# A change to a kernel

A Trainium2 kernel in raw Bass. Each change is traced through the code before it is run; then its result is given, and at the end why.

## The inputs

From the reference program:

~~~python
kernel_name = 'mk_adj_ffn_d2_adj_256_c34b57'
~~~

The reference program's inputs, by name, type and shape:

~~~text
x: float32 [3327, 256]
adj: float32 [3327, 3327]
L0_gnn_W: float32 [256, 256]
L0_ffn_Wg: float32 [8, 256]
L0_ffn_bg: float32 [8]
L0_ffn_W1: float32 [8, 1024, 256]
L0_ffn_b1: float32 [8, 1024]
L0_ffn_W2: float32 [8, 256, 1024]
L0_ffn_b2: float32 [8, 256]
L1_gnn_W: float32 [256, 256]
L1_gnn_b: float32 [256]
L1_ffn_ln_w: float32 [256]
L1_ffn_ln_b: float32 [256]
L1_ffn_W: float32 [256, 256]
L1_ffn_b: float32 [256]
~~~

## The kernel

This version passes the check below. Parts that the changes do not touch are left out, as marked.

~~~python
from contextlib import ExitStack
import concourse.bass as bass
from concourse import mybir
F32 = mybir.dt.float32
F32R = mybir.dt.float32r
U32 = mybir.dt.uint32
I32 = mybir.dt.int32
ALU = mybir.AluOpType
ACT = mybir.ActivationFunctionType
AX = mybir.AxisListType
P = 128
N = 3327
NT = (N + P - 1) // P
NPAD = NT * P
LAST = N - (NT - 1) * P
D = 256
KD = D // P
E = 8
# ... lines 19 to 22 left out
PT = 3
PANEL = PT * P
PANELS = NT // PT
LT = NT - PANELS * PT
LPANEL = LT * P
CT = 2
# ... lines 29 to 31 left out
TW = 256
REG = ((N + TW - 1) // TW + 1) * TW
TILES = (2 * N + E * (TW - 1)) // TW
# ... lines 35 to 40 stand in the diff
        self.ones = sb("ones", [P, P])
        self.negones = sb("negones", [P, P])
        self.before = sb("before", [P, P])
        self.valid = sb("valid", [P, P])
        self.mhalf = sb("mhalf", [P, NT])
# ... lines 46 to 58 stand in the diff
def tensors(nc, stack):
    def sb(name, shape, dt=F32):
        return stack.enter_context(nc.sbuf_tensor(name, shape, dt))
    def ps(name, shape, dt=F32):
        return stack.enter_context(nc.psum_tensor(name, shape, dt))
    return sb, ps
def semaphores(nc, stack, tag):
    held = []
    def clear():
        nc.clear_and_free_semaphores(held)
        nc.all_engine_barrier()
    stack.callback(clear)
    def sem(name):
        held.append(nc.alloc_semaphore(f"{tag}_{name}"))
        return held[-1]
    return sem
def constants_block(nc, g):
    with ExitStack() as ctx:
        sem = semaphores(nc, ctx, "const")
        filled = sem("filled")
        block = ctx.enter_context(nc.Block())
        @block.gpsimd
        def _(pool):
# ... lines 82 to 84 left out
            pool.memset(g.mhalf[:], -0.5).then_inc(filled, 1)
            pool.wait_ge(filled, 1)
            pool.affine_select(out=g.ident[:], in_=g.ident[:], compare_op=ALU.not_equal, fill=1.0, base=0,
                               pattern=[[-1, P]], channel_multiplier=1)
            pool.affine_select(out=g.before[:], in_=g.ones[:], compare_op=ALU.is_gt, fill=0.0, base=0,
                               pattern=[[1, P]], channel_multiplier=-1)
# ... lines 91 to 97 stand in the diff
        ring = sb("deg_ring", [P, CHUNKS, CW])
        part = sb("deg_part", [P, 3, PANEL])
        colsum = sb("deg_colsum", [P, NPAD])
# ... lines 101 to 104 left out
        rstd = sb("sup_rstd", [P, NT])
# ... lines 106 to 111 left out
        has = sb("sup_has", [P, NT])
        root = sb("sup_root", [P, NT])
# ... lines 114 to 119 stand in the diff
        parts_done = sem("parts_done")
        colsum_done = sem("colsum_done")
        dchain = sem("dchain")
        stats_done, norm_done = sem("stats_done"), sem("norm_done")
        pchain = sem("pchain")
        xn_done, tr_done, xnT_done, mm_done, sup_done = (sem(n) for n in ("xn", "tr", "xnT", "mm", "sup"))
        deg_mm, deg_done, dinv_done = (sem(n) for n in ("degmm", "deg", "dinv"))
        GROUPS = [(0, 4), (4, 8), (8, CHUNKS)]
        group_of = [next(k for k, (a, b) in enumerate(GROUPS) if a <= c < b) for c in range(CHUNKS)]
        block = ctx.enter_context(nc.Block())
        @block.sync
        def _(sp):
            sp.dma_start(g.x[:], x_in.rearrange("(t p) d -> p t d", p=P)).then_inc(x_loaded, 16)
            sp.dma_start(w[:], w0.rearrange("(k p) n -> p k n", p=P)).then_inc(w_loaded, 16)
            with sp.Fori(0, PANELS) as p:
                for c in range(CHUNKS):
                    if c in (a for a, _ in GROUPS):
                        sp.wait_ge(chunks_used, p * 3 + group_of[c] + 1)
                    sp.dma_start(ring[:, c, :], adjt[bass.ds((p * CHUNKS + c) * P, P), :]).then_inc(chunk_loaded[c], 16)
            for c in range(CHUNKS):
# ... lines 140 to 145 stand in the diff
            dve.sem_inc(chunks_used, 3)
            dve.sem_inc(colsum_done, 1)
            dve.wait_ge(x_loaded, 16)
            for t in range(NT):
                dve.bn_stats(stats[:, t, :], g.x[:, t, :]).then_inc(dchain, 1)
            chain.n = NT
            dve.wait_ge(dchain, NT)
            for t in range(NT):
# ... lines 154 to 159 stand in the diff
                        dve.wait_ge(colsum_done, p + 1)
# ... lines 161 to 163 left out
                    dve.tensor_reduce(part[:, k, :], blocks, AX.X, ALU.add).then_inc(chunks_used, 1)
                dve.wait_ge(chunks_used, p * 3 + 6)
                dve.tensor_reduce(colsum[:, bass.ds(p * PANEL, PANEL)], part[:].rearrange("p k i -> p i k"),
                                  AX.X, ALU.add).then_inc(colsum_done, 1)
# ... lines 168 to 174 left out
            dve.tensor_reduce(colsum[:, PANELS * PANEL:NPAD], part[:, :, 0:LPANEL].rearrange("p k i -> p i k"),
                              AX.X, ALU.add).then_inc(colsum_done, 1)
# ... lines 177 to 181 left out
            dve.tensor_tensor(g.dinv1[:], root[:], has[:], ALU.mult)
# ... lines 183 to 188 stand in the diff
            pool.tensor_scalar(negshift[:], shift[:], -1.0, 0.0, ALU.mult, ALU.add).then_inc(norm_done, 1)
            pool.wait_ge(deg_done, 1)
            pool.tensor_tensor(g.dinv0[:], deg[:], g.mhalf[:, 0:NT], ALU.pow).then_inc(dinv_done, 1)
            pool.tensor_tensor(root[:], degc[:], g.mhalf[:, 0:NT], ALU.pow).then_inc(dinv_done, 1)
# ... lines 193 to 209 left out
        def _(pe):
# ... lines 211 to 224 left out
            pe.wait_ge(colsum_done, PANELS + 2)
# ... lines 226 to 232 stand in the diff
        sh = sb(f"{tag}_sh", [P, NT, D], F32R)
# ... lines 234 to 241 left out
        stats = sb(f"{tag}_stats", [P, PT, 6])
        mv = sb(f"{tag}_mv", [P, PT, 2])
        veps = sb(f"{tag}_veps", [P, PT])
# ... lines 245 to 250 stand in the diff
        s_done, sh_done, sl_done = sem("s"), sem("sh"), sem("sl")
        hi_done, lo_done, mm_done = sem("hi"), sem("lo"), sem("mm")
        evicted, tr_done, add_done, act_done, x_done = (sem(n) for n in ("evicted", "tr", "add", "act", "x"))
# ... lines 254 to 259 stand in the diff
                panel(p, p)
            with eng.Fori(0, (PANELS - 2) // 2) as i:
                for m in (2, 3):
# ... lines 263 to 268 stand in the diff
            return (m * CHUNKS + c) % 2
        def rows(p, m):
# ... lines 271 to 280 stand in the diff
                        row = (p * CHUNKS + c) * P
                        src = adjt[row:row + P, :] if isinstance(p, int) else adjt[bass.ds(row, P), :]
# ... lines 283 to 291 stand in the diff
                               ACT.Copy).then_inc(sh_done, 1)
            def evict(p, m):
                act.wait_ge(mm_done, p * CHUNKS)
                if m >= 2:
                    act.wait_ge(tr_done, p - 1)
                w = width(m - 1)
                for d in range(KD):
                    last = act.activation(out_t[:, d, 0:w], acc[(m - 1) % 2][d][:, 0:w], ACT.Copy)
                last.then_inc(evicted, 1)
            def scale(p, m):
                n, _ = rows(p, m)
                act.wait_ge(add_done, p)
                act.wait_ge(dscale_done, p)
                if m >= 2:
                    act.wait_ge(x_done, p - 1)
                for t in range(n):
                    last = act.activation(delta[:, t, :], plus_s[:, t, :], ACT.Relu if relu else ACT.Copy,
                                          scale=dscale[:, t:t + 1])
                last.then_inc(act_done, 1)
            def normalise(p, m):
# ... lines 312 to 322 stand in the diff
                for c in range(CHUNKS):
# ... lines 324 to 327 left out
                    act.activation(hi[:, parity(m, c), 0:w], raw[:, c, 0:w], ACT.Copy).then_inc(hi_done, 1)
                    if m == 0 and c + 1 < CHUNKS:
                        round_s(c + 1)
                    if m >= 1 and c == 1:
# ... lines 332 to 343 stand in the diff
            def scale_s(c):
                for t in range(c * CT, (c + 1) * CT):
                    if column_scale is None:
# ... lines 347 to 351 left out
            def rest_of_s(c):
                tiles = slice(c * CT, (c + 1) * CT)
# ... lines 354 to 356 left out
            def add_s(p, m):
                n, tiles = rows(p, m)
                if m >= 2:
                    dve.wait_ge(act_done, p - 1)
                dve.tensor_copy(dscale[:, 0:n], dinv[:, tiles]).then_inc(dscale_done, 1)
                dve.wait_ge(tr_done, p)
                if m == 1:
                    dve.wait_ge(s_done, CHUNKS)
                dve.tensor_tensor(plus_s[:, 0:n, :], psT[:, 0:n, 0:D], s_row[:, tiles, :], ALU.add).then_inc(add_done, 1)
            def add_to_x(p, m):
                n, tiles = rows(p, m)
                dve.wait_ge(act_done, p)
                dve.tensor_tensor(g.x[:, tiles, :], g.x[:, tiles, :], delta[:, 0:n, :], ALU.add).then_inc(x_done, 1)
# ... lines 370 to 379 left out
            def aggregate(p, m):
                n, _ = rows(p, m)
                if m >= 2:
                    dve.wait_ge(shift_done, p - 1)
                wait_apart(dve, st_done, p, passed)
# ... lines 385 to 390 stand in the diff
                    scale_s(1)
                    rest_of_s(0)
                for c in range(CHUNKS):
                    w = CT * width(m)
                    dve.wait_ge(hi_done, p * CHUNKS + (c + 1))
                    dve.tensor_tensor(lo[:, parity(m, c), 0:w], raw[:, c, 0:w],
                                      hi[:, parity(m, c), 0:w].bitcast(F32), ALU.subtract).then_inc(lo_done, 1)
# ... lines 398 to 401 left out
                    if m >= 1:
# ... lines 403 to 417 stand in the diff
                if m >= 2:
                    pool.wait_ge(hn_done, p - 1)
                pool.wait_ge(eps_done, p)
                pool.tensor_tensor(rstd[:, 0:n], veps[:, 0:n], g.mhalf[:, 0:n], ALU.pow).then_inc(rstd_done, 1)
                pool.wait_ge(rstd_done, p)
# ... lines 423 to 429 stand in the diff
                n, _ = rows(p, m)
# ... lines 431 to 440 stand in the diff
                    if m >= 2 and c == 0:
# ... lines 442 to 446 left out
                    for q in range(CT):
                        j = c * CT + q
                        cols = slice(q * w, (q + 1) * w)
                        for d in range(KD):
                            fs = slice(d * P, (d + 1) * P)
                            for k, (s, a) in enumerate(((sh, hi), (sh, lo), (sl, hi))):
# ... lines 453 to 643 stand in the diff
        sem = semaphores(nc, ctx, "moe")
        HALF = TW // P
# ... lines 646 to 655 left out
        meta = sb("moe_meta", [P, 2, HALF, 2], U32)
# ... lines 657 to 663 left out
        zero = sb("moe_zero", [(ROWS - NPAD) // 4, D])
# ... lines 665 to 689 left out
        passed = sem("passed")
        pairs = HB // 2
        DCH = NCH - len(POOL_CH)
        block = ctx.enter_context(nc.Block())
# ... lines 694 to 913 left out
        sb, ps = tensors(nc, ctx)
        sem = semaphores(nc, ctx, "std")
# ... lines 916 to 920 left out
        rstd = sb("std_rstd", [P, NT])
# ... lines 922 to 933 left out
        psT = [ps(f"std_psT{k}", [P, KD, P]) for k in range(2)]
# ... lines 935 to 940 left out
        dchain, stats_done, pchain, norm_done = sem("dchain"), sem("stats"), sem("pchain"), sem("norm")
        xn_done, tr_done, xnT_done, mm_done, z_done = (sem(n) for n in ("xn", "tr", "xnT", "mm", "z"))
        sum_done, mean_done, zc_done, sq_done, var_mm = (sem(n) for n in ("sum", "mean", "zc", "sq", "varmm"))
        var_done, root_done, diag_done, bc_done = (sem(n) for n in ("var", "root", "diag", "bc"))
        block = ctx.enter_context(nc.Block())
        FIRST = NT // 2
        @block.sync
        def _(sp):
            rows = x_rows[0:NPAD, :].rearrange("(t p) d -> p t d", p=P)
            sp.dma_start(g.x[:, 0:FIRST, :], rows[:, 0:FIRST, :]).then_inc(x_loaded[0], 16)
            sp.dma_start(g.x[:, FIRST:NT, :], rows[:, FIRST:NT, :]).then_inc(x_loaded[1], 16)
            sp.dma_start(w[:], w1.rearrange("(k p) n -> p k n", p=P)).then_inc(w_loaded, 16)
            sp.dma_start(b[:], b1).then_inc(w_loaded, 16)
# ... lines 954 to 985 left out
        def _(pool):
            chain = Chain(pool, pchain)
            pool.wait_ge(stats_done, 1)
            chain(pool.tensor_tensor(rstd[:], veps[:], g.mhalf[:, 0:NT], ALU.pow))
            chain(pool.tensor_tensor(shift[:], mv[:, :, 0], rstd[:], ALU.mult))
            pool.tensor_scalar(negshift[:], shift[:], -1.0, 0.0, ALU.mult, ALU.add).then_inc(norm_done, 1)
            pool.wait_ge(var_done, 1)
            pool.tensor_tensor(std[:], var[:], half[:], ALU.pow).then_inc(root_done, 1)
# ... lines 994 to 1048 left out
def steps_block(nc, g, wt_in, lw_in, lb_in, b_in, h0, out):
    with ExitStack() as ctx:
        sb, ps = tensors(nc, ctx)
        sem = semaphores(nc, ctx, "ffn")
        Q = 2
        G = NT // Q
        W = Q * D
        BODY = 4
        R = 4
# ... lines 1058 to 1074 left out
        rstd = sb("ffn_rstd", [P, NT])
# ... lines 1076 to 1079 left out
        psT = [ps(f"ffn_psT{k}", [P, Q * KD, P]) for k in range(R)]
        psH = [ps(f"ffn_psH{k}", [P, W]) for k in range(R)]
        psW = psT[0][:, 0:Q, :]
        loaded, wprep, delta_done, w_ready = sem("loaded"), sem("wprep"), sem("delta"), sem("w_ready")
# ... lines 1084 to 1088 left out
        summed, stored = sem("summed"), sem("stored")
        passed = sem("passed")
# ... lines 1091 to 1093 left out
        block = ctx.enter_context(nc.Block())
        def run(eng, slot):
            for n in range(2 * G):
                slot(n, n, lambda k: k // 2)
            with eng.Fori(0, (STEPS - 2) // BODY) as i:
                for k in range(BODY * G):
                    slot(i * (BODY * G) + (2 * G + k), 2 * G + k, lambda m: i * (BODY * G // 2) + m // 2)
            for n in range(STEPS * G, END + NORM):
                slot(n, n, lambda k: k // 2)
# ... lines 1103 to 1271 left out
def two_layer_graph_network(nc, x, adjt, adjl, w0, wg, bg, wall, eb1, eb2, w1, b1, ffw, lw, lb, fb, out):
    xn_rows = nc.dram_tensor("xn_rows", (ROWS, D), F32, kind="Internal").ap()
    x_rows = nc.dram_tensor("x_rows", (ROWS, D), F32, kind="Internal").ap()
    table = nc.dram_tensor("slot_table", (SLOTS, 2), U32, kind="Internal").ap()
    with ExitStack() as ctx:
        sb, _ = tensors(nc, ctx)
        g = Shared(sb)
        sched = sb("sched", [1, 2, TILES + 1], I32)
        constants_block(nc, g)
# ... lines 1281 to 1290 stand in the diff
            s_row = sb1("l1_s", [P, NT, D])
            h0 = sb1("l1_h0", [P, NT, D])
            column_scale = sb1("l1_column_scale", [P, D])
# ... lines 1294 to 1327 left out
~~~

## The check

Each version is built for the chip and then run in the instruction-level simulator with its race detector on. The run must end, and the outputs must be finite and agree with the reference within bounds. A version can fail by a data race, a semaphore race, a deadlock, NaN or inf, wrong values, a read of memory that it has not written, or a refusal by the build. The simulator fills memory that was never written with NaN and refuses most reads of bytes that still belong to an earlier tile. The race detector takes semaphore waits and drains, with what follows from them, as order. Queue order serves between TensorE's matmuls and transposes, except in the row-tile case below; on another engine it does not order a compute instruction's write after an earlier compute instruction's read, whatever the distance. It also counts as data races, when nothing orders them, two engines on one PSUM bank and 32-partition quadrant, reads included; two matmuls from different row tiles of one tiling mode into one bank and quadrant; and two Pool instructions in which different Q7 cores both read or both write the same 16 partitions, the cores being counted from each operand's start partition. A wait on an engine's compute instruction covers its earlier compute instructions. Most reads of SBUF or PSUM bytes last written under another tensor's name are refused, padding included.

## Change 1, to the kernel above

~~~diff
--- before.py
+++ after.py
@@ -35,6 +35,7 @@
 SLOTS = E * REG + (TILES + 1) * TW
 ROWS = NPAD + TW
 KMAX = (N + TW - 1) // TW
+INITP = SLOTS // (2 * TW)
 class Shared:
     def __init__(self, sb):
         self.ident = sb("ident", [P, P])
@@ -46,13 +47,31 @@
         self.dinv0 = sb("dinv0", [P, NT])
         self.dinv1 = sb("dinv1", [P, NT])
         self.x = sb("x", [P, NT, D])
+class Routing:
+    def __init__(self, sb, wg, bg, xn_rows, x_rows, table, sched):
+        self.wg, self.bg, self.xn_rows, self.x_rows, self.table, self.sched = wg, bg, xn_rows, x_rows, table, sched
+        self.wg_sb = sb("rt_wg", [P, KD, E])
+        self.bg_sb = sb("rt_bg", [1, E])
+        self.rev_i = sb("rt_rev_i", [P, E], I32)
+        self.rev = sb("rt_rev", [P, E])
+        self.reg_i = sb("rt_reg_i", [P, E], I32)
+        self.reg = sb("rt_reg", [P, E])
+        self.k_i = sb("rt_k_i", [P, KMAX], I32)
+        self.kf = sb("rt_k", [P, KMAX])
+        self.t_i = sb("rt_t_i", [P, TILES + 1], I32)
+        self.tf = sb("rt_t", [P, TILES + 1])
+        self.token = sb("rt_token", [P, NT], U32)
+        self.free = sb("rt_free", [P, PT + 1, E])
 class Chain:
-    def __init__(self, eng, sem):
-        self.eng, self.sem, self.n = eng, sem, 0
+    def __init__(self, eng, sem, passed=None):
+        self.eng, self.sem, self.n, self.passed = eng, sem, 0, passed
     def __call__(self, ins):
-        self.n += 1
+        self.n = self.n + 1
         ins.then_inc(self.sem, 1)
-        self.eng.wait_ge(self.sem, self.n)
+        if self.passed is None:
+            self.eng.wait_ge(self.sem, self.n)
+        else:
+            wait_apart(self.eng, self.sem, self.n, self.passed)
 def wait_apart(eng, sem, value, passed):
     eng.wait_ge(sem, value)
     eng.sem_inc(passed, 1)
@@ -91,7 +110,7 @@
             pool.affine_select(out=g.valid[:], in_=g.ones[:], compare_op=ALU.is_ge, fill=0.0, base=LAST - 1,
                                pattern=[[0, P]], channel_multiplier=-1).then_inc(filled, 1)
             pool.wait_ge(filled, 2)
-def support_block(nc, g, x_in, w0, adjt, adjl, sp_):
+def support_block(nc, g, x_in, w0, adjt, adjl, sp_, route):
     with ExitStack() as ctx:
         sb, ps = tensors(nc, ctx)
         sem = semaphores(nc, ctx, "sup")
@@ -114,6 +133,9 @@
         psT = [ps(f"sup_psT{k}", [P, KD, P]) for k in range(2)]
         psS = [ps(f"sup_psS{k}", [P, D]) for k in range(2)]
         psD = ps("sup_psD", [P, NT])
+        init = sb("rt_init", [INITP, 2, TW, 2], U32)
+        zero = sb("rt_zero", [P, TW // P, D])
+        filled, stored = sem("filled"), sem("stored")
         x_loaded, w_loaded = sem("x_loaded"), sem("w_loaded")
         chunk_loaded = [sem(f"chunk{c}") for c in range(CHUNKS)]
         chunks_used = sem("chunks_used")
@@ -140,6 +162,13 @@
                 if c in (a for a, _ in GROUPS):
                     sp.wait_ge(chunks_used, PANELS * 3 + group_of[c] + 1)
                 sp.dma_start(ring[:, c, 0:LCW], adjl[c * P:(c + 1) * P, :]).then_inc(chunk_loaded[c], 16)
+            sp.wait_ge(filled, 2)
+            sp.dma_start(route.xn_rows[NPAD:ROWS, :].rearrange("(t p) d -> p t d", p=P), zero[:]).then_inc(stored, 16)
+            sp.dma_start(route.table.rearrange("(p m) c -> p m c", p=INITP),
+                         init[:].rearrange("p a m c -> p (a m) c")).then_inc(stored, 16)
+            sp.dma_start(route.wg_sb[:], route.wg.rearrange("(k p) e -> p k e", p=P)).then_inc(stored, 16)
+            sp.dma_start(route.bg_sb[:], route.bg).then_inc(stored, 16)
+            sp.wait_ge(stored, 64)
         @block.vector
         def _(dve):
             chain = Chain(dve, dchain)
@@ -154,6 +183,12 @@
                 last = dve.bn_aggr(mv[:, t, :], stats[:, t, :])
             chain(last)
             dve.tensor_scalar(veps[:], mv[:, :, 1], LN_EPS, None, ALU.add).then_inc(stats_done, 1)
+            dve.wait_ge(filled, 1)
+            dve.tensor_copy(route.rev[:], route.rev_i[:])
+            dve.tensor_copy(route.reg[:], route.reg_i[:])
+            dve.tensor_copy(route.free[:, PT, :], route.reg_i[:])
+            dve.tensor_copy(route.kf[:], route.k_i[:])
+            dve.tensor_copy(route.tf[:], route.t_i[:])
             with dve.Fori(0, PANELS) as p:
                 for k, (a, b) in enumerate(GROUPS):
                     if k == 0:
@@ -183,6 +218,14 @@
         @block.gpsimd
         def _(pool):
             chain = Chain(pool, pchain)
+            pool.iota(route.rev_i[:], [[-1, E]], base=E, channel_multiplier=0)
+            pool.iota(route.reg_i[:], [[REG, E]], base=0, channel_multiplier=0)
+            pool.iota(route.k_i[:], [[TW, KMAX]], base=0, channel_multiplier=0)
+            pool.iota(route.t_i[:], [[1, TILES + 1]], base=0, channel_multiplier=0).then_inc(filled, 1)
+            pool.iota(route.token[:], [[P, NT]], base=0, channel_multiplier=1)
+            pool.iota(init[:, :, :, 0], [[0, 2], [1, TW]], base=NPAD, channel_multiplier=0)
+            pool.memset(init[:, :, :, 1], 0)
+            pool.memset(zero[:], 0.0).then_inc(filled, 1)
             pool.wait_ge(stats_done, 1)
             chain(pool.tensor_tensor(rstd[:], veps[:], g.mhalf[:, 0:NT], ALU.pow))
             chain(pool.tensor_tensor(shift[:], mv[:, :, 0], rstd[:], ALU.mult))
@@ -226,7 +269,7 @@
             for t in range(NT):
                 last = pe.matmul(psD[:, t:t + 1], colsum[:, t * P:(t + 1) * P], g.ones[:, 0:1], start=True, stop=True)
             last.then_inc(deg_mm, 1)
-def graph_block(nc, g, tag, adjt, adjl, s_row, dinv, column_scale, relu, hn):
+def graph_block(nc, g, tag, adjt, adjl, s_row, dinv, column_scale, relu, hn, route=None):
     with ExitStack() as ctx:
         sb, ps = tensors(nc, ctx)
         sem = semaphores(nc, ctx, tag)
@@ -245,6 +288,29 @@
         rstd = sb(f"{tag}_rstd", [P, PT])
         mr = sb(f"{tag}_mr", [P, PT])
         shift = sb(f"{tag}_shift", [P, PT])
+        if route:
+            n2 = [P, PT]
+            hn = sb("rt_hn", [P, 2, PT, D])
+            hT = sb("rt_hT", [P, PT, D])
+            sc = sb("rt_scores", [P, PT, E])
+            sc2 = sb("rt_scores2", [P, PT, E])
+            best = [sb(f"rt_best{k}", n2) for k in range(2)]
+            first_one = [sb(f"rt_first{k}", n2) for k in range(2)]
+            hot = [sb(f"rt_hot{k}", [P, PT, E]) for k in range(2)]
+            work = [sb(f"rt_work{k}", [P, PT, E]) for k in range(2)]
+            chosen = sb("rt_chosen", [P, PT, E])
+            diff = sb("rt_diff", n2)
+            ex = sb("rt_ex", n2)
+            ex1 = sb("rt_ex1", n2)
+            pos = sb("rt_pos", [P, PT, E])
+            slot_f = [sb(f"rt_slotf{k}", n2) for k in range(2)]
+            slot = [sb(f"rt_slot{k}", n2, U32) for k in range(2)]
+            prob = [sb(f"rt_prob{k}", n2) for k in range(2)]
+            meta = sb("rt_meta", [P, 2, PT, 2], U32)
+            psR = ps("rt_psR", [P, 3, PT * E])
+            hback, hT_done, gate_done, chosen_done = sem("hback"), sem("hT"), sem("gate"), sem("chosen")
+            exp_in, exp_out, rank_done, slots_done = sem("exp_in"), sem("exp_out"), sem("rank"), sem("slots")
+            dchain, stored, scattered, slots_used = sem("dchain"), sem("stored"), sem("scattered"), sem("slots_used")
         acc = [[ps(f"{tag}_acc{b}{d}", [P, PANEL]) for d in range(KD)] for b in range(2)]
         psT = ps(f"{tag}_psT", [P, PT, 512])
         chunk_loaded = [sem(f"chunk{c}") for c in range(CHUNKS)]
@@ -254,6 +320,7 @@
         dscale_done, st_done, aggr_done, hn_done = sem("dscale"), sem("stats"), sem("aggr"), sem("hn")
         eps_done, rstd_done, mr_done, shift_done = sem("eps"), sem("rstd"), sem("mr"), sem("shift")
         passed = sem("passed")
+        LINKS = 12 + 3 + 1 + PT + 1 + 4
         block = ctx.enter_context(nc.Block())
         def run(eng, panel, finish):
             for p in range(2):
@@ -263,6 +330,8 @@
                     panel(i * 2 + m, m)
             panel(PANELS, PANELS)
             finish(PANELS + 1, PANELS + 1)
+            if route:
+                finish(PANELS + 2, PANELS + 2)
         def width(m):
             return PANEL if m < PANELS else LPANEL
         def parity(m, c):
@@ -271,10 +340,28 @@
             n = PT if m <= PANELS else LT
             first = (p - 1) * PT
             return n, (slice(first, first + n) if isinstance(p, int) else bass.ds(first, n))
+        def routed(m):
+            return 0 if m < 2 else PT if m <= PANELS + 1 else LT
         @block.sync
         def _(sp):
+            def store(p, m):
+                n = routed(m)
+                if not route or not n:
+                    return
+                first = (p - 2) * PT
+                tiles = slice(first, first + n) if isinstance(p, int) else bass.ds(first, n)
+                rows_of = slice(first * P, (first + n) * P) if isinstance(p, int) else bass.ds(first * P, n * P)
+                sp.wait_ge(hn_done, p - 1)
+                for to, rows_ in ((route.xn_rows, hn[:, m % 2, 0:n, :]), (route.x_rows, g.x[:, tiles, :])):
+                    sp.dma_start(to[rows_of, :].rearrange("(t p) d -> p t d", p=P), rows_).then_inc(stored, 16)
+            def finish(p, m):
+                store(p, m)
+                if route and m == PANELS + 2:
+                    sp.wait_ge(stored, 32 * (PANELS + 2))
             def panel(p, m):
                 for c in range(CHUNKS):
+                    if c == 4:
+                        store(p, m)
                     if m >= 1:
                         sp.wait_ge(lo_done, p * CHUNKS + (c + 1 - CHUNKS))
                     if m < PANELS:
@@ -283,9 +370,12 @@
                     else:
                         src = adjl[c * P:(c + 1) * P, :]
                     sp.dma_start(raw[:, c, 0:CT * width(m)], src).then_inc(chunk_loaded[c], 16)
-            run(sp, panel, lambda p, m: None)
+            run(sp, panel, finish)
         @block.scalar
         def _(act):
+            if route:
+                for counted, by in ((hback, 1), (gate_done, 1), (slots_done, 1), (slots_used, 1), (stored, 32)):
+                    act.sem_inc(counted, by)
             def round_s(c):
                 act.wait_ge(s_done, c + 1)
                 act.activation(sh[:, c * CT:(c + 1) * CT, :], s_row[:, c * CT:(c + 1) * CT, :],
@@ -312,11 +402,24 @@
                 n, _ = rows(p, m)
                 first = (p - 1) * PT
                 act.wait_ge(shift_done, p)
+                if route and m >= 2:
+                    act.wait_ge(stored, (p - 1) * 32)
+                    act.wait_ge(hback, p - 1)
                 for t in range(n):
                     tile = slice(first + t, first + t + 1) if isinstance(p, int) else bass.ds(first + t, 1)
-                    last = act.activation(hn[:, tile, :], g.x[:, tile, :], ACT.Identity, scale=rstd[:, t:t + 1],
+                    to = hn[:, (m - 1) % 2, t:t + 1, :] if route else hn[:, tile, :]
+                    last = act.activation(to, g.x[:, tile, :], ACT.Identity, scale=rstd[:, t:t + 1],
                                           bias=shift[:, t:t + 1])
                 last.then_inc(hn_done, 1)
+            def copy_turned(p, m):
+                n = routed(m)
+                act.wait_ge(hback, p)
+                act.wait_ge(gate_done, p - 1)
+                act.activation(hT[:, 0:n, :], psT[:, 0:n, D:2 * D], ACT.Copy).then_inc(hT_done, 1)
+            def exponent(p, m):
+                n = routed(m)
+                act.wait_ge(exp_in, p - 1)
+                act.activation(ex[:, 0:n], diff[:, 0:n], ACT.Exp).then_inc(exp_out, 1)
             def panel(p, m):
                 if m == 0:
                     round_s(0)
@@ -332,12 +435,21 @@
                         evict(p, m)
                     if m >= 1 and c == 6:
                         scale(p, m)
+                    if route and m >= 2 and c == 2:
+                        copy_turned(p, m)
+                    if route and m >= 2 and c == 8:
+                        exponent(p, m)
                 if m >= 1:
                     normalise(p, m)
             def finish(p, m):
-                evict(p, m)
-                scale(p, m)
-                normalise(p, m)
+                if m == PANELS + 1:
+                    evict(p, m)
+                if route:
+                    copy_turned(p, m)
+                    exponent(p, m)
+                if m == PANELS + 1:
+                    scale(p, m)
+                    normalise(p, m)
             run(act, panel, finish)
         @block.vector
         def _(dve):
@@ -385,6 +497,91 @@
                 for t in range(n):
                     last = dve.bn_aggr(mv[:, t, :], stats[:, t, :])
                 last.then_inc(aggr_done, 1)
+            def chain_from(p, k):
+                c = Chain(dve, dchain, passed)
+                c.n = (p - 2) * LINKS + k
+                return c
+            def choose(p, m):
+                n = routed(m)
+                bc = [P, n, E]
+                revb = route.rev[:].unsqueeze(1).broadcast_to(bc)
+                wait_apart(dve, gate_done, p, passed)
+                wait_apart(dve, slots_used, p - 1, passed)
+                chain = chain_from(p, 0)
+                chain(dve.tensor_copy(sc[:, 0:n, :], psR[:, 0, 0:n * E].rearrange("p (t e) -> p t e", e=E)))
+                for k, s in enumerate((sc, sc2)):
+                    chain(dve.tensor_reduce(best[k][:, 0:n], s[:, 0:n, :], AX.X, ALU.max))
+                    chain(dve.tensor_tensor(work[0][:, 0:n, :], s[:, 0:n, :],
+                                            best[k][:, 0:n].unsqueeze(2).broadcast_to(bc), ALU.is_equal))
+                    chain(dve.tensor_tensor(work[1][:, 0:n, :], work[0][:, 0:n, :], revb, ALU.mult))
+                    chain(dve.tensor_reduce(first_one[k][:, 0:n], work[1][:, 0:n, :], AX.X, ALU.max))
+                    chain(dve.tensor_tensor(hot[k][:, 0:n, :], revb,
+                                            first_one[k][:, 0:n].unsqueeze(2).broadcast_to(bc), ALU.is_equal))
+                    if k == 0:
+                        chain(dve.scalar_tensor_tensor(out=sc2[:, 0:n, :], in0=hot[0][:, 0:n, :], scalar=-3.0e38,
+                                                       in1=sc[:, 0:n, :], op0=ALU.mult, op1=ALU.add))
+                dve.tensor_tensor(diff[:, 0:n], best[1][:, 0:n], best[0][:, 0:n], ALU.subtract).then_inc(exp_in, 1)
+                if m < PANELS + 2:
+                    dve.tensor_tensor(chosen[:, 0:n, :], hot[0][:, 0:n, :], hot[1][:, 0:n, :],
+                                      ALU.add).then_inc(chosen_done, 1)
+                else:
+                    chain(dve.tensor_tensor(chosen[:, 0:n, :], hot[0][:, 0:n, :], hot[1][:, 0:n, :], ALU.add))
+                    dve.tensor_scalar(chosen[:, n - 1, :], chosen[:, n - 1, :], g.valid[:, 0:1], None,
+                                      ALU.mult).then_inc(chosen_done, 1)
+            def give_slots(p, m):
+                n = routed(m)
+                first = (p - 2) * PT
+                tiles = slice(first, first + n) if isinstance(p, int) else bass.ds(first, n)
+                chain = chain_from(p, 12)
+                free = route.free
+                wait_apart(dve, exp_out, p - 1, passed)
+                chain(dve.tensor_scalar(ex1[:, 0:n], ex[:, 0:n], 1.0, None, ALU.add))
+                chain(dve.reciprocal(prob[0][:, 0:n], ex1[:, 0:n]))
+                chain(dve.tensor_tensor(prob[1][:, 0:n], ex[:, 0:n], prob[0][:, 0:n], ALU.mult))
+                for k in range(2):
+                    dve.tensor_copy(meta[:, k, 0:n, 0], route.token[:, tiles])
+                    dve.tensor_copy(meta[:, k, 0:n, 1].bitcast(F32), prob[k][:, 0:n])
+                wait_apart(dve, rank_done, p - 1, passed)
+                chain(dve.tensor_copy(free[:, 0, :], free[:, PT, :]))
+                for t in range(n):
+                    chain(dve.tensor_tensor(free[:, t + 1, :], free[:, t, :], psR[:, 2, t * E:(t + 1) * E], ALU.add))
+                chain(dve.tensor_tensor(pos[:, 0:n, :], free[:, 0:n, :],
+                                        psR[:, 1, 0:n * E].rearrange("p (t e) -> p t e", e=E), ALU.add))
+                for k in range(2):
+                    chain(dve.tensor_tensor(work[k][:, 0:n, :], hot[k][:, 0:n, :], pos[:, 0:n, :], ALU.mult))
+                    chain(dve.tensor_reduce(slot_f[k][:, 0:n], work[k][:, 0:n, :], AX.X, ALU.add))
+                    last = dve.tensor_copy(slot[k][:, 0:n], slot_f[k][:, 0:n])
+                last.then_inc(slots_done, 1)
+            def schedule():
+                chain = chain_from(PANELS + 3, 0)
+                count = sb("rt_count", [P, E])
+                cmp = sb("rt_cmp", [P, E, KMAX])
+                ntl = sb("rt_ntl", [P, E])
+                cum = sb("rt_cum", [P, E])
+                tb = [P, TILES + 1, E]
+                le = sb("rt_le", tb)
+                le2 = sb("rt_le2", tb)
+                eidx = sb("rt_eidx", [P, TILES + 1])
+                first_t = sb("rt_first_t", [P, TILES + 1])
+                rowf = [sb(f"rt_rowf{k}", [P, TILES + 1]) for k in range(4)]
+                chain(dve.tensor_tensor(count[:], route.free[:, LT, :], route.reg[:], ALU.subtract))
+                bc = [P, E, KMAX]
+                chain(dve.tensor_tensor(cmp[:], count[:].unsqueeze(2).broadcast_to(bc),
+                                        route.kf[:].unsqueeze(1).broadcast_to(bc), ALU.is_gt))
+                chain(dve.tensor_reduce(ntl[:], cmp[:], AX.X, ALU.add))
+                chain(dve.tensor_tensor_scan(cum[:], g.ones[:, 0:E], ntl[:], 0.0, ALU.mult, ALU.add))
+                chain(dve.tensor_tensor(le[:], cum[:].unsqueeze(1).broadcast_to(tb),
+                                        route.tf[:].unsqueeze(2).broadcast_to(tb), ALU.is_le))
+                dve.tensor_reduce(eidx[:], le[:], AX.X, ALU.add)
+                chain(dve.tensor_tensor(le2[:], le[:], ntl[:].unsqueeze(1).broadcast_to(tb), ALU.mult))
+                chain(dve.tensor_reduce(first_t[:], le2[:], AX.X, ALU.add))
+                chain(dve.tensor_tensor(rowf[0][:], route.tf[:], first_t[:], ALU.subtract))
+                chain(dve.tensor_scalar(rowf[1][:], rowf[0][:], float(TW), None, ALU.mult))
+                dve.tensor_scalar(rowf[3][:], eidx[:], float(E - 1), None, ALU.min)
+                chain(dve.scalar_tensor_tensor(out=rowf[2][:], in0=eidx[:], scalar=float(REG), in1=rowf[1][:],
+                                               op0=ALU.mult, op1=ALU.add))
+                dve.tensor_copy(route.sched[:, 0, :], rowf[2][0:1, :])
+                dve.tensor_copy(route.sched[:, 1, :], rowf[3][0:1, :])
             def panel(p, m):
                 if m == 0:
                     scale_s(0)
@@ -403,15 +600,27 @@
                         stage = {4: add_s, 8: add_to_x, 9: statistics, 10: aggregate}.get(c)
                         if stage:
                             stage(p, m)
+                    if route and m >= 2 and c == 6:
+                        choose(p, m)
+                    if route and m >= 2 and c == 11:
+                        give_slots(p, m)
             def finish(p, m):
-                for stage in (add_s, add_to_x, statistics, aggregate):
-                    stage(p, m)
+                if m == PANELS + 1:
+                    add_s(p, m)
+                if route:
+                    choose(p, m)
+                if m == PANELS + 1:
+                    add_to_x(p, m)
+                    statistics(p, m)
+                    aggregate(p, m)
+                if route:
+                    give_slots(p, m)
+                if m == PANELS + 2:
+                    schedule()
             run(dve, panel, finish)
         @block.gpsimd
         def _(pool):
             def scale_and_shift(p, m):
-                if m == 0:
-                    return
                 n, _ = rows(p, m)
                 wait_apart(pool, aggr_done, p, passed)
                 pool.tensor_scalar(veps[:, 0:n], mv[:, 0:n, 1], 1.0, LN_EPS, ALU.mult, ALU.add).then_inc(eps_done, 1)
@@ -423,7 +632,26 @@
                 pool.tensor_tensor(mr[:, 0:n], mv[:, 0:n, 0], rstd[:, 0:n], ALU.mult).then_inc(mr_done, 1)
                 wait_apart(pool, mr_done, p, passed)
                 pool.tensor_scalar(shift[:, 0:n], mr[:, 0:n], -1.0, 0.0, ALU.mult, ALU.add).then_inc(shift_done, 1)
-            run(pool, scale_and_shift, scale_and_shift)
+            def scatter(p, m):
+                n = routed(m)
+                wait_apart(pool, slots_done, p, passed)
+                for t in range(n):
+                    rows_ = LAST if m == PANELS + 2 and t == n - 1 else P
+                    for k in range(2):
+                        pool.indirect_dma_start(route.table,
+                                                bass.IndirectOffsetOnAxis(ap=slot[k][0:rows_, t:t + 1], axis=0),
+                                                meta[0:rows_, k, t, :], None).then_inc(scattered, 16)
+                if m < PANELS + 2:
+                    pool.wait_ge(scattered, (p - 1) * (2 * PT * 16))
+                    pool.sem_inc(slots_used, 1)
+            def panel(p, m):
+                if 1 <= m <= PANELS + 1:
+                    scale_and_shift(p, m)
+                if route and m >= 2:
+                    scatter(p, m)
+                if route and m == PANELS + 2:
+                    pool.wait_ge(scattered, 2 * NT * 16)
+            run(pool, panel, panel)
         @block.tensor
         def _(pe):
             def turn_back(p, m):
@@ -431,10 +659,45 @@
                 pe.wait_ge(evicted, p)
                 if m >= 2:
                     pe.wait_ge(add_done, p - 1)
+                    if route:
+                        pe.wait_ge(hT_done, p - 1)
                 for t in range(n):
                     for d in range(KD):
                         last = pe.transpose(psT[:, t, d * P:(d + 1) * P], out_t[:, d, t * P:(t + 1) * P], g.ident[:])
                 last.then_inc(tr_done, 1)
+            def turn_normed(p, m):
+                pe.wait_ge(hn_done, p - 1)
+                pe.wait_ge(add_done, p - 1)
+                for t in range(routed(m)):
+                    for k in range(KD):
+                        last = pe.transpose(psT[:, t, D + k * P:D + (k + 1) * P], hn[:, m % 2, t, k * P:(k + 1) * P],
+                                            g.ident[:])
+                last.then_inc(hback, 1)
+            def gate(p, m):
+                pe.wait_ge(hT_done, p - 1)
+                pe.wait_ge(slots_done, p - 1)
+                for t in range(routed(m)):
+                    to = psR[:, 0, t * E:(t + 1) * E]
+                    for k in range(KD):
+                        pe.matmul(to, hT[:, t, k * P:(k + 1) * P], route.wg_sb[:, k, :], start=(k == 0), stop=False)
+                    last = pe.matmul(to, g.ones[0:1, :], route.bg_sb[0:1, :], start=False, stop=True)
+                last.then_inc(gate_done, 1)
+            def rank(p, m):
+                n = routed(m)
+                flat = chosen[:, 0:n, :].rearrange("p t e -> p (t e)")
+                pe.wait_ge(chosen_done, p - 1)
+                pe.matmul(psR[:, 1, 0:n * E], g.before[:], flat, start=True, stop=True)
+                pe.matmul(psR[:, 2, 0:n * E], g.ones[:], flat, start=True, stop=True).then_inc(rank_done, 1)
+            def finish(p, m):
+                if m == PANELS + 1:
+                    if route:
+                        turn_normed(p, m)
+                    turn_back(p, m)
+                elif route:
+                    turn_normed(p, m)
+                if route:
+                    gate(p, m)
+                    rank(p, m)
             def panel(p, m):
                 w = width(m)
                 for c in range(CHUNKS):
@@ -453,191 +716,15 @@
                                 last = pe.matmul(acc[m % 2][d][:, 0:w], s[:, j, fs], a[:, b, cols],
                                                  start=(j == 0 and k == 0), stop=(j == NT - 1 and k == 2))
                     last.then_inc(mm_done, 1)
+                    if route and m >= 2 and c == 1:
+                        turn_normed(p, m)
                     if m >= 1 and c == 3:
                         turn_back(p, m)
-            run(pe, panel, turn_back)
-def routing_block(nc, g, wg, bg, hn, xn_rows, x_rows, table, sched):
-    with ExitStack() as ctx:
-        sb, ps = tensors(nc, ctx)
-        sem = semaphores(nc, ctx, "route")
-        wg_sb = sb("rt_wg", [P, KD, E])
-        bg_sb = sb("rt_bg", [1, E])
-        zero = sb("rt_zero", [P, TW // P, D])
-        hT = sb("rt_hT", [P, 2, KD, P])
-        sc = sb("rt_scores", [P, NT, E])
-        rev_i = sb("rt_rev_i", [P, E], I32)
-        rev = sb("rt_rev", [P, E])
-        reg_i = sb("rt_reg_i", [P, E], I32)
-        reg = sb("rt_reg", [P, E])
-        k_i = sb("rt_k_i", [P, KMAX], I32)
-        kf = sb("rt_k", [P, KMAX])
-        t_i = sb("rt_t_i", [P, TILES + 1], I32)
-        tf = sb("rt_t", [P, TILES + 1])
-        keep = sb("rt_keep", [P, E, NT])
-        best = [sb(f"rt_best{k}", [P, NT]) for k in range(2)]
-        first = [sb(f"rt_first{k}", [P, NT]) for k in range(2)]
-        hot = [sb(f"rt_hot{k}", [P, NT, E]) for k in range(2)]
-        work = sb("rt_work", [P, NT, E])
-        sc2 = sb("rt_scores2", [P, NT, E])
-        mask = sb("rt_mask", [P, NT, E])
-        diff = sb("rt_diff", [P, NT])
-        ex = sb("rt_ex", [P, NT])
-        ex1 = sb("rt_ex1", [P, NT])
-        prob = [sb(f"rt_prob{k}", [P, NT]) for k in range(2)]
-        tot = sb("rt_tot", [P, E, NT])
-        incl = sb("rt_incl", [P, E, NT])
-        base = sb("rt_base", [P, E, NT])
-        base2 = sb("rt_base2", [P, E, NT])
-        pos = sb("rt_pos", [P, NT, E])
-        slot_f = [sb(f"rt_slotf{k}", [P, NT]) for k in range(2)]
-        slot = [sb(f"rt_slot{k}", [P, NT], U32) for k in range(2)]
-        meta = sb("rt_meta", [P, 2, NT, 2], U32)
-        init = sb("rt_init", [P, SLOTS // P, 2], U32)
-        initf = sb("rt_initf", [P, SLOTS // P])
-        ntl = sb("rt_ntl", [P, E])
-        cmp = sb("rt_cmp", [P, E, KMAX])
-        cum = sb("rt_cum", [P, E])
-        le = sb("rt_le", [P, TILES + 1, E])
-        le2 = sb("rt_le2", [P, TILES + 1, E])
-        eidx = sb("rt_eidx", [P, TILES + 1])
-        first_t = sb("rt_first_t", [P, TILES + 1])
-        rowf = sb("rt_rowf", [P, TILES + 1])
-        rowf2 = sb("rt_rowf2", [P, TILES + 1])
-        psT = [ps(f"rt_psT{k}", [P, KD, P]) for k in range(2)]
-        psG = ps("rt_psG", [P, NT, E])
-        psR = ps("rt_psR", [P, NT * E])
-        psC = ps("rt_psC", [P, NT * E])
-        loaded, iotas, init_done = sem("loaded"), sem("iotas"), sem("init")
-        zero_done, tr_done, hT_done, gate_done = sem("zero"), sem("tr"), sem("hT"), sem("gate")
-        dchain, exp_in, exp_out, mask_done, rank_done = (sem(n) for n in ("dchain", "exp_in", "exp_out", "mask", "rank"))
-        slots_done, sched_done, stored, scattered = (sem(n) for n in ("slots", "sched", "stored", "scattered"))
-        block = ctx.enter_context(nc.Block())
-        @block.sync
-        def _(sp):
-            sp.dma_start(wg_sb[:], wg.rearrange("(k p) e -> p k e", p=P)).then_inc(loaded, 16)
-            sp.dma_start(bg_sb[:], bg).then_inc(loaded, 16)
-            sp.dma_start(xn_rows[0:NPAD, :].rearrange("(t p) d -> p t d", p=P), hn[:]).then_inc(stored, 16)
-            sp.dma_start(x_rows[0:NPAD, :].rearrange("(t p) d -> p t d", p=P), g.x[:]).then_inc(stored, 16)
-            sp.wait_ge(zero_done, 1)
-            sp.dma_start(xn_rows[NPAD:ROWS, :].rearrange("(t p) d -> p t d", p=P), zero[:]).then_inc(stored, 16)
-            sp.wait_ge(init_done, 1)
-            sp.dma_start(table.rearrange("(p m) c -> p m c", p=P), init[:]).then_inc(stored, 16)
-            sp.wait_ge(stored, 64)
-        @block.gpsimd
-        def _(pool):
-            pool.memset(zero[:], 0.0).then_inc(zero_done, 1)
-            pool.iota(rev_i[:], [[-1, E]], base=E, channel_multiplier=0)
-            pool.iota(reg_i[:], [[REG, E]], base=0, channel_multiplier=0)
-            pool.iota(k_i[:], [[TW, KMAX]], base=0, channel_multiplier=0)
-            pool.iota(t_i[:], [[1, TILES + 1]], base=0, channel_multiplier=0)
-            pool.iota(meta[:, :, :, 0], [[0, 2], [P, NT]], base=0, channel_multiplier=1)
-            pool.memset(keep[:], 1.0)
-            pool.iota(init[:, :, 0], [[1, SLOTS // P]], base=0, channel_multiplier=SLOTS // P)
-            pool.memset(init[:, :, 1], 0).then_inc(iotas, 1)
-            pool.wait_ge(iotas, 1)
-            pool.memset(keep[:, :, 0:1], 0.0).then_inc(iotas, 1)
-            pool.wait_ge(slots_done, 1)
-            pool.wait_ge(stored, 64)
-            for t in range(NT):
-                rows = P if t < NT - 1 else LAST
-                for k in range(2):
-                    pool.indirect_dma_start(table, bass.IndirectOffsetOnAxis(ap=slot[k][0:rows, t:t + 1], axis=0),
-                                            meta[0:rows, k, t, :], None).then_inc(scattered, 16)
-            pool.wait_ge(scattered, 16 * 2 * NT)
-        @block.scalar
-        def _(act):
-            for t in range(NT):
-                act.wait_ge(tr_done, t + 1)
-                if t >= 2:
-                    act.wait_ge(gate_done, t - 1)
-                act.activation(hT[:, t % 2], psT[t % 2][:], ACT.Copy).then_inc(hT_done, 1)
-            act.wait_ge(exp_in, 1)
-            act.activation(ex[:], diff[:], ACT.Exp).then_inc(exp_out, 1)
-        @block.tensor
-        def _(pe):
-            pe.wait_ge(loaded, 32)
-            for t in range(NT + 1):
-                if t < NT:
-                    if t >= 2:
-                        pe.wait_ge(hT_done, t - 1)
-                    for k in range(KD):
-                        last = pe.transpose(psT[t % 2][:, k, :], hn[:, t, k * P:(k + 1) * P], g.ident[:])
-                    last.then_inc(tr_done, 1)
-                if t >= 1:
-                    u = t - 1
-                    pe.wait_ge(hT_done, u + 1)
-                    for k in range(KD):
-                        pe.matmul(psG[:, u, :], hT[:, u % 2, k, :], wg_sb[:, k, :], start=(k == 0), stop=False)
-                    pe.matmul(psG[:, u, :], g.ones[0:1, :], bg_sb[0:1, :], start=False, stop=True).then_inc(gate_done, 1)
-            pe.wait_ge(mask_done, 1)
-            flat = mask[:].rearrange("p t e -> p (t e)")
-            pe.matmul(psR[:], g.before[:], flat, start=True, stop=True)
-            pe.matmul(psC[:], g.ones[:], flat, start=True, stop=True).then_inc(rank_done, 1)
-        @block.vector
-        def _(dve):
-            chain = Chain(dve, dchain)
-            dve.wait_ge(iotas, 2)
-            chain(dve.tensor_scalar(init[:, :, 0], init[:, :, 0], TW - 1, None, ALU.bitwise_and))
-            chain(dve.tensor_scalar(initf[:], init[:, :, 0], float(NPAD), None, ALU.add))
-            dve.tensor_copy(init[:, :, 0], initf[:]).then_inc(init_done, 1)
-            dve.tensor_copy(rev[:], rev_i[:])
-            dve.tensor_copy(reg[:], reg_i[:])
-            dve.tensor_copy(kf[:], k_i[:])
-            dve.tensor_copy(tf[:], t_i[:])
-            dve.wait_ge(gate_done, NT)
-            chain(dve.tensor_copy(sc[:], psG[:]))
-            bc = [P, NT, E]
-            scores = [sc, sc2]
-            revb = rev[:].unsqueeze(1).broadcast_to(bc)
-            for k in range(2):
-                s = scores[k]
-                chain(dve.tensor_reduce(best[k][:], s[:], AX.X, ALU.max))
-                chain(dve.tensor_tensor(work[:], s[:], best[k][:].unsqueeze(2).broadcast_to(bc), ALU.is_equal))
-                chain(dve.tensor_tensor(work[:], work[:], revb, ALU.mult))
-                chain(dve.tensor_reduce(first[k][:], work[:], AX.X, ALU.max))
-                chain(dve.tensor_tensor(hot[k][:], revb, first[k][:].unsqueeze(2).broadcast_to(bc), ALU.is_equal))
-                if k == 0:
-                    chain(dve.scalar_tensor_tensor(out=sc2[:], in0=hot[0][:], scalar=-3.0e38, in1=sc[:],
-                                                   op0=ALU.mult, op1=ALU.add))
-            dve.tensor_tensor(diff[:], best[1][:], best[0][:], ALU.subtract).then_inc(exp_in, 1)
-            chain(dve.tensor_tensor(mask[:], hot[0][:], hot[1][:], ALU.add))
-            dve.tensor_scalar(mask[:, NT - 1, :], mask[:, NT - 1, :], g.valid[:, 0:1], None, ALU.mult).then_inc(mask_done, 1)
-            dve.wait_ge(exp_out, 1)
-            chain(dve.tensor_scalar(ex1[:], ex[:], 1.0, None, ALU.add))
-            chain(dve.reciprocal(prob[0][:], ex1[:]))
-            chain(dve.tensor_tensor(prob[1][:], ex[:], prob[0][:], ALU.mult))
-            for k in range(2):
-                dve.tensor_copy(meta[:, k, :, 1].bitcast(F32), prob[k][:])
-            dve.wait_ge(rank_done, 1)
-            chain(dve.tensor_copy(tot[:], psC[:].rearrange("p (t e) -> p e t", e=E)))
-            chain(dve.tensor_tensor_scan(incl[:].rearrange("p e t -> p (e t)"), keep[:].rearrange("p e t -> p (e t)"),
-                                         tot[:].rearrange("p e t -> p (e t)"), 0.0, ALU.mult, ALU.add))
-            chain(dve.tensor_tensor(base[:], incl[:], tot[:], ALU.subtract))
-            chain(dve.tensor_tensor(base2[:], base[:], reg[:].unsqueeze(2).broadcast_to([P, E, NT]), ALU.add))
-            chain(dve.tensor_tensor(pos[:], psR[:].rearrange("p (t e) -> p t e", e=E),
-                                    base2[:].rearrange("p e t -> p t e"), ALU.add))
-            for k in range(2):
-                chain(dve.tensor_tensor(work[:], hot[k][:], pos[:], ALU.mult))
-                chain(dve.tensor_reduce(slot_f[k][:], work[:], AX.X, ALU.add))
-                last = dve.tensor_copy(slot[k][:], slot_f[k][:])
-            last.then_inc(slots_done, 1)
-            counts = incl[:, :, NT - 1:NT].broadcast_to([P, E, KMAX])
-            chain(dve.tensor_tensor(cmp[:], counts, kf[:].unsqueeze(1).broadcast_to([P, E, KMAX]), ALU.is_gt))
-            chain(dve.tensor_reduce(ntl[:], cmp[:], AX.X, ALU.add))
-            chain(dve.tensor_tensor_scan(cum[:], g.ones[:, 0:E], ntl[:], 0.0, ALU.mult, ALU.add))
-            tb = [P, TILES + 1, E]
-            chain(dve.tensor_tensor(le[:], cum[:].unsqueeze(1).broadcast_to(tb),
-                                    tf[:].unsqueeze(2).broadcast_to(tb), ALU.is_le))
-            chain(dve.tensor_reduce(eidx[:], le[:], AX.X, ALU.add))
-            chain(dve.tensor_tensor(le2[:], le[:], ntl[:].unsqueeze(1).broadcast_to(tb), ALU.mult))
-            chain(dve.tensor_reduce(first_t[:], le2[:], AX.X, ALU.add))
-            chain(dve.tensor_tensor(rowf[:], tf[:], first_t[:], ALU.subtract))
-            chain(dve.tensor_scalar(rowf2[:], rowf[:], float(TW), None, ALU.mult))
-            chain(dve.scalar_tensor_tensor(out=rowf[:], in0=eidx[:], scalar=float(REG), in1=rowf2[:],
-                                           op0=ALU.mult, op1=ALU.add))
-            dve.tensor_copy(sched[:, 0, :], rowf[0:1, :])
-            chain(dve.tensor_scalar(first_t[:], eidx[:], float(E - 1), None, ALU.min))
-            dve.tensor_copy(sched[:, 1, :], first_t[0:1, :])
+                    if route and m >= 2 and c == 4:
+                        gate(p, m)
+                    if route and m >= 2 and c == 8:
+                        rank(p, m)
+            run(pe, panel, finish)
 def experts_block(nc, g, wall, b1, b2, xn_rows, x_rows, table, sched):
     with ExitStack() as ctx:
         sb, ps = tensors(nc, ctx)
@@ -1281,10 +1368,9 @@
         with ExitStack() as layer0:
             sb0, _ = tensors(nc, layer0)
             s_row = sb0("l0_s", [P, NT, D])
-            hn = sb0("l0_hn", [P, NT, D])
-            support_block(nc, g, x, w0, adjt, adjl, s_row)
-            graph_block(nc, g, "g0", adjt, adjl, s_row, g.dinv0, None, True, hn)
-            routing_block(nc, g, wg, bg, hn, xn_rows, x_rows, table, sched)
+            route = Routing(sb0, wg, bg, xn_rows, x_rows, table, sched)
+            support_block(nc, g, x, w0, adjt, adjl, s_row, route)
+            graph_block(nc, g, "g0", adjt, adjl, s_row, g.dinv0, None, True, None, route)
         experts_block(nc, g, wall, eb1, eb2, xn_rows, x_rows, table, sched)
         with ExitStack() as layer1:
             sb1, _ = tensors(nc, layer1)
~~~

### Trace

1. Hunks in order.
 - Constants and classes: `INITP`; a new `Routing` holder; `Chain` gains `passed`.
 - `support_block`: `rt_init`, `rt_zero`, `filled`, `stored`; iotas on Pool, casts on DVE, four DMAs on SP.
 - `graph_block`: `route` buffers, bank `psR`, 14 semaphores, `LINKS`, and a second `finish(PANELS + 2)`.
 - SP `store`; ACT `sem_inc` seeds, `copy_turned`, `exponent`, two-slot `hn`; DVE `choose`, `give_slots`, `schedule`; Pool `scatter`; PE `turn_normed`, `gate`, `rank`.
 - `routing_block` removed; the call site passes `route`.

2. Sizes. N=3327 gives NT=26, PANELS=8, LT=2, CHUNKS=13, KMAX=13, REG=3584, TILES=33. SLOTS=8*3584+34*256=37376, and INITP=37376//512=73, exact. `init` is [73, 2, 256, 2], so the table view with p=73 and m=512 matches. Its pattern 256..., base NPAD, repeated twice, gives NPAD + (row mod 256).

3. Support block. Does DVE read `rev_i` before Pool writes it? `filled` reaches 1 on the fourth iota, which covers the earlier three, and `dve.wait_ge(filled, 1)` precedes the copies. SP waits for 2 before storing `zero` and `init`. `sp.wait_ge(stored, 64)` counts four DMAs of 16, so the table is initialised before any scatter of the next block. Closed.

4. PSUM: `acc` takes 4 banks, `psT` 3, `psR` 1, total 8. It fits. Does PE write a `psT` bank while ACT or DVE reads it? `turn_normed(p)` waits `add_done` p-1, so the earlier `add_s` is over. `turn_back(p)` waits `hT_done` p-1, the count after `copy_turned(p)` (first at p=2, count 1). `add_s(p)` waits `tr_done` p, behind that. In `psR`, `gate` waits `slots_done` p-1, seeded with 1, so at p=3 it needs 2, that is, `give_slots(2)`. `rank` follows `chosen_done`, which lies behind DVE's copy of scores. Closed for the bank.

5. Deadlock at the tail, p=10: `turn_normed` needs `hn_done` 9, given by `normalise(9)` in the first finish; `choose(10)` needs `gate_done` 10 = seed + 9 and `slots_used` 9 = seed + 8 increments from scatters p=2..9. Pool's final wait is 52*16=832 with 8*96+64=832 issued. SP's wait is 320 = 32 seed + 9*32. No cycle appears.

6. `hn` slots. `normalise(p)` writes slot (m-1)%2 after `act.wait_ge(stored, (p - 1) * 32)`. Is store(p-1), which read that slot, certain to be complete? At p=3 the wait is 64: seed 32 plus store(2)'s 32. But SP issues store(3) at c==4 of panel 3 after `hn_done` 2 only, while `normalise(3)` runs at the panel's end. SP does not wait on `stored` before store(3) is issued. The Trainium skill's DMA page warns that two DMAs in flight sharing one semaphore can meet a wait with the later one's early increments. Could store(3) help meet the 64 before store(2) has read everything? In actual timing a whole panel separates the two stores. It is a suspicion that stays open as a semaphore race, with a possible overwrite of `hn` beneath it.

7. Chain counts on DVE, an ordinary panel. `choose` makes 1 (copy) + 5 + 1 + 5 = 12 links from (p-2)*24. `diff` and `chosen` increment other semaphores. `give_slots` starts at `chain_from(p, 12)`: 3 + 1 + PT(3) + 1 + 4 = 12 more, total 24 = LINKS. At p=2: choose ends at 12, the `ex1` write makes 13, and the wait is 13. Correct. At p=9 the base is 168 and the same holds.

8. Last panel, m=10, p=10, base 8*24=192, n=LT=2. Choose makes the 12 links, to 204. Then the else branch adds a link: `chain(dve.tensor_tensor(chosen[...], ...))`, to 205. `give_slots` still calls `chain_from(p, 12)`, so `c.n` is 204. Is something compensating? The total is 13 + 3 + 1 + 2 + 1 + 4 = 24, so the missing third tile restores 216 and `schedule`, starting from 9*24=216, is in step. Inside `give_slots`, however, nothing restores it until the end.

9. Run of that function. `chain(dve.tensor_scalar(ex1...))`: `n` becomes 205 and the wait is `dchain` >= 205. The semaphore already holds 205 from the `chosen` link; this instruction itself makes 206. So the wait passes before `ex1` has been written. Next, `dve.reciprocal(prob[0], ex1)` reads `ex1`. Between them stand only that satisfied wait and `sem_inc(passed, 1)`, which is a sequencer operation.

10. Could queue order on DVE cover this? The skill's VectorE page says the per-instruction DRAIN does not make a same-engine read after write safe without a semaphore or an intervening DVE instruction. The two here are adjacent. The check takes waits and drains as order, and there is no explicit drain. The next link is alike: reciprocal makes 207, the wait is 206, then `prob[1]` reads `prob[0]`. The later waits lag by one as well: `free[t+1]` is read by the next addition, `pos` by `work[0]`, `work[k]` by its reduction.

11. Does any other wait cover `ex1` first? `wait_apart(dve, exp_out, p - 1, passed)` precedes the write and orders ACT's `ex`, not DVE's own result. `rank_done` comes after both. No cover exists.

12. Remaining places briefly. `schedule` reads `free[:, LT, :]`: the lagging chain is made good by the first wait of 217 only after `count` has already read `free`. That read comes after `slots_done`-tagged work, and the wait of 216 at the last reduction covers increments up to 216 only if the final link is counted; the last link's wait is 215, still past the `free` additions. `eidx` is covered by the following link's wait, which includes earlier instructions. `meta` and `slot` are held for Pool by `slots_done` on the last copy.

13. Weighing. The skewed chain in the last routed panel is certain on every schedule: two adjacent DVE instructions write and read `ex1` with a wait already met. The `stored` wait is the other suspicion and lies earlier in the program; if the suspicion is right, it would count as a semaphore race, or show as `hn` rewritten under a DMA. The forecast is a data race, with the semaphore race as the alternative.

Verdict before the run: it fails with a data race (chance of passing: 6 in 100).

### Result

The version failed with a data race.

~~~text
RaceCondition: Single-core race (core 0)
READ(rt_ex1) without proper synchronization with prior op WRITE(rt_ex1) which is DVE instruction #605, but this READ is only synchronized with DVE instructions through #603.
Prior Instruction I-2642 : DVE TensorScalarPtr out=[dt.float32@rt_ex1_set:[[3, 128], [1, 2]]] in=[dt.float32@rt_ex_set:[[3, 128], [1, 2]], 1] op0=AluOpType.add reverse0=False op1=AluOpType.bypass reverse1=False apply_transpose=False is_tensor_scalar_addr=False is_scalar_tensor_tensor=False is_tensor_tensor_scan=False negate_second_output=False  update:S[g0_dchain]++1
Current Instruction I-2645 : DVE Reciprocal out=[dt.float32@rt_prob0_set:[[3, 128], [1, 2]]] in=[dt.float32@rt_ex1_set:[[3, 128], [1, 2]]]  update:S[g0_dchain]++1
~~~

## Trying a fix

Steps 8 and 9 found it: rt_ex1's write, #605, is synchronized only through #603, because chain_from(p, 12) omits the last panel's thirteenth link. The start must be 13 there. Step 6's suspicion, if it holds, needs ordered increments of `stored`, so SP must wait before each store.

~~~diff
--- before.py
+++ after.py
@@ -353,4 +353,5 @@
                 rows_of = slice(first * P, (first + n) * P) if isinstance(p, int) else bass.ds(first * P, n * P)
                 sp.wait_ge(hn_done, p - 1)
+                sp.wait_ge(stored, (p - 1) * 32)
                 for to, rows_ in ((route.xn_rows, hn[:, m % 2, 0:n, :]), (route.x_rows, g.x[:, tiles, :])):
                     sp.dma_start(to[rows_of, :].rearrange("(t p) d -> p t d", p=P), rows_).then_inc(stored, 16)
@@ -533,5 +534,5 @@
                 first = (p - 2) * PT
                 tiles = slice(first, first + n) if isinstance(p, int) else bass.ds(first, n)
-                chain = chain_from(p, 12)
+                chain = chain_from(p, 12 if m < PANELS + 2 else 13)
                 free = route.free
                 wait_apart(dve, exp_out, p - 1, passed)
~~~

The last panel now starts at 205, so the wait after ex1 is 206; its 11 links end at 216, where schedule starts. Each store issues only after the previous count: 32 from the seed at p=2, 64 at p=3, up to 288 at p=10, then 320 at the end. All are reachable, so no deadlock is expected. The remaining risk is a fault hidden later in the run or in left-out code. Chance of passing: 84 in 100.

The patched version passed the check.

The pass confirms the two hunks together, not on a chip. Starting at 13 cures the chain; the first hunk makes SP wait before each store, and no run tested it alone. "SP must wait before each store" is too strong: one semaphore per `hn` slot, awaited in `normalise`, would also do. "rt_ex1's write, #605, is synchronized only through #603" misreads the message: that is the read.

## Why change 1 failed

A wait in such a chain protects a result only if its count takes in that result's own increment or that of a later instruction of the same engine; the wait after `ex1` took in neither. In the earlier panels `choose` makes exactly 12 links, so the same lines are safe there.

A chip is at risk too. The Trainium skill's VectorE page reports stale reads between consecutive DVE instructions without a semaphore, and says the DRAIN does not prevent them; this pair was not run on one.

The trace in hindsight. Steps 8 to 11 decided it, and hold.

Corrections:
- Step 1: "14 semaphores". The route branch makes 12.
- Step 12: "the wait of 216 at the last reduction". With `n` starting at 204 and 11 links, it is 215, as the same step later says. 215 still covers the `free` additions, which end at 211.
- Step 13: "it would count as a semaphore race". No run bears this out: the failing run reached the last routed panel without such a report, and the patched version adds a wait there.

With or without the added wait, the increments of `store(3)` are not ordered after the wait for 64 in `normalise(3)`. What a chip does was not run.

CHUNKS=13 rested on a left-out line.

To carry over. When a hand-counted semaphore chain is split between two functions, recount the links in each special branch and compare every hard-coded starting count with it. A later shortfall, here one tile fewer, can restore the total and hide waits that lag by one in between.
